# A change to a kernel

A Trainium2 kernel in raw Bass. Each change is traced through the code before it is run; then its result is given, and at the end why.

## The inputs

The reference program's inputs, by name, type and shape:

~~~text
x: float32 [16, 128, 256]
ctx_1024: float32 [16, 128, 256]
mask_Bx1xS2_ik1: int32 [16, 1, 128]
L0_ffn_in_proj_w: float32 [4, 768, 256]
L0_ffn_in_proj_b: float32 [4, 768]
L0_ffn_out_proj_w: float32 [4, 256, 256]
L0_ffn_out_proj_b: float32 [4, 256]
L0_ffn_ln1_w: float32 [4, 256]
L0_ffn_ln1_b: float32 [4, 256]
L0_ffn_lin1_w: float32 [4, 1024, 256]
L0_ffn_lin1_b: float32 [4, 1024]
L0_ffn_lin2_w: float32 [4, 256, 1024]
L0_ffn_lin2_b: float32 [4, 256]
L0_ffn_ln2_w: float32 [4, 256]
L0_ffn_ln2_b: float32 [4, 256]
L0_ffn_gate_w: float32 [4, 256]
L0_ffn_gate_b: float32 [4]
L1_xattn_Wq: float32 [256, 256]
L1_xattn_bq: float32 [256]
L1_xattn_Wk: float32 [256, 256]
L1_xattn_bk: float32 [256]
L1_xattn_Wv: float32 [256, 256]
L1_xattn_bv: float32 [256]
L1_xattn_Wo: float32 [256, 256]
L1_xattn_bo: float32 [256]
L1_ffn_index_b: int32 [512]
L1_ffn_index_t: int32 [512]
L1_ffn_sw1: float32 [128, 256]
L1_ffn_sb1: float32 [128]
L1_ffn_sw2: float32 [128, 256]
L1_ffn_sb2: float32 [128]
L1_ffn_sw3: float32 [256, 128]
L1_ffn_sb3: float32 [256]
L1_ffn_s_ln_g: float32 [128]
L1_ffn_s_ln_b: float32 [128]
L1_ffn_sg_w: float32 [1, 256]
L1_ffn_sg_b: float32 [1]
L1_ffn_eg_w: float32 [8, 256]
L1_ffn_eg_b: float32 [8]
L1_ffn_exp_bias: float32 [8]
L1_ffn_ew1: float32 [8, 128, 256]
L1_ffn_eb1: float32 [8, 128]
L1_ffn_ew2: float32 [8, 128, 256]
L1_ffn_eb2: float32 [8, 128]
L1_ffn_ew3: float32 [8, 256, 128]
L1_ffn_eb3: float32 [8, 256]
L1_ffn_sel_ln_g: float32 [128]
L1_ffn_sel_ln_b: float32 [128]
~~~

## The kernel

This version passes the check below. Parts that the changes do not touch are left out, as marked.

~~~python
import concourse.bass as bass
from concourse import mybir
from contextlib import ExitStack
B, S, D = 16, 128, 256
KC = D // 128
H, HD = 16, 16
E, TOPK = 4, 2
DFF = 1024
FC = DFF // 128
EM, HM, M = 8, 128, 512
MT = M // 128
UNITS = B * TOPK
# ... lines 13 to 68 left out
def encoder_kernel(nc, x_d, ctx_d, mask_d, maskt_d, w_d, wc_d, vec_d, vc_d, b1_d, gw_d, gb_d, sw_d, sv_d, tw_d, tvec_d, tg_d, tb_d,
# ... lines 70 to 76 left out
    with stack:
# ... lines 78 to 128 left out
        mv = sb("mv", [128, 6, 2])
# ... lines 130 to 175 left out
        (a_stats, a_var, a_veps, a_rstd, a_q, a_T, a_hi, a_split, a_s, a_m01, a_neg, a_sm, a_sn, a_max, a_bias,
         a_p, a_pT, a_pTs, a_pv, a_rsum, a_keep, a_x, a_gstats, a_gvar, a_gveps, a_grstd, a_g, a_gm, a_gmean) = (
            sem("a_" + n) for n in ("stats", "var", "veps", "rstd", "q", "T", "hi", "split", "s", "m01", "neg", "sm",
# ... lines 179 to 183 left out
        (y_stats, y_var, y_veps, y_rstd, y_ready, yT_psum, yT_hi, yT_ready) = (
            sem("y_" + n) for n in ("stats", "var", "veps", "rstd", "ready", "T_psum", "T_hi", "T_ready"))
# ... lines 186 to 203 left out
        s_g, s_gst, s_gvar, s_gveps, s_grs, s_gn, s_gg, s_z, s_zT, s_zhi, s_zsplit, s_o, s_sh, s_sum = (
            a_bias, a_gstats, a_gvar, a_gveps, a_grstd, a_p, a_pT, a_pTs, a_pv, a_rsum, a_keep, a_g, a_gm, a_gmean)
# ... lines 206 to 250 left out
        PAIRS = B // 2
        def gate_ps(i):
            k = 2 + 4 * (i % 2) if i < PAIRS - 1 else 3 + 4 * (i % 2)
# ... lines 254 to 257 left out
        def _(sp):
# ... lines 259 to 292 left out
            assert E == PAIRS // 2
            for i in range(PAIRS - 1):
# ... lines 295 to 298 left out
                if i + 3 < PAIRS:
# ... lines 300 to 306 left out
            sp.wait_ge(w_lo_ready, PAIRS * 3)
            sp.wait_ge(w_lo_quarter, PAIRS)
# ... lines 309 to 373 left out
        def _(pe):
# ... lines 375 to 427 left out
            def gate_sums(i):
                n = counts(i)
                slot = 2 + 2 * (i % 2)
                for j in range(2):
# ... lines 432 to 436 left out
                    last.then_inc(a_gm, 1)
# ... lines 438 to 446 left out
            for i in range(PAIRS):
                if i + 1 < PAIRS:
# ... lines 449 to 455 left out
                if i + 1 < PAIRS:
# ... lines 457 to 462 left out
                if i + 2 < PAIRS:
                    dense(i)
            pe.wait_ge(a_gmean, PAIRS * 2 - 6)
            gate_sums(PAIRS - 2)
            pe.wait_ge(y_ready, 1)
            transposed(lambda c: y[:, 128 * c:128 * c + 128], 4, 0, KC).then_inc(yT_psum, 1)
            gate_sums(PAIRS - 1)
# ... lines 470 to 530 left out
            def scores_T(u, causal):
                pe.wait_ge(mT_sb, u + 1)
                if causal:
                    mask_columns(u, (0,))
                pe.wait_ge(qk_split, u + 1)
                for c in range(KC):
                    for s in range(2):
                        terms = ((khm, qh), (khm, ql), (klm, qh), (None, None))
                        for k, (kt, qt) in enumerate(terms):
                            for g in range(4):
                                r = slice(32 * g, 32 * g + 32)
                                lhs = selb[r, 2 * c + s, :] if kt is None else kt[r, c, s, :]
                                rhs = mT[r, :] if qt is None else qt[r, c, :]
                                stop = k == 3 and (not causal or (c == KC - 1 and s == 1))
                                last = mm(att[:, g, 2 * c + s, :], lhs, rhs, start=(not causal and k == 0), stop=stop)
                last.then_inc(st_psum, 1)
# ... lines 547 to 574 left out
            def x1_transposes(u):
                pe.wait_ge(x1_ready, u + 1)
                transposed(lambda c: x1[:, 128 * c:128 * c + 128], 6, 0, KC).then_inc(x1T_psum, 1)
            def hidden(u, half, base, e):
                if half == 1:
                    pe.wait_ge(x1T_split, u + 1)
                elif not isinstance(u, int) or u > 0:
                    pe.wait_ge(res2, u)
                def w(t, c, j):
                    return t[:, ds(base + (W_L1 + 512 * half + 128 * j + c * DFF), 128)]
                for j in range(4):
                    b0 = 512 * half + 128 * j
                    dst = ps[:, 7 - half, 128 * j:128 * j + 128]
                    mm(dst, b1hl[:, b0:b0 + 128], row_of(e), start=True, stop=False)
                    for c in range(KC):
                        mm(dst, w(w_hi, c, j), xh[:, c, :], start=False, stop=False)
                        mm(dst, w(w_hi, c, j), xl[:, c, :], start=False, stop=False)
                        last = mm(dst, w(w_lo, c, j), xh[:, c, :], start=False, stop=(c == KC - 1))
                last.then_inc(h_b if half else h_a, 1)
            def second(u, half, base):
                if half == 1:
                    pe.wait_ge(hl_b, u + 1)
                    pe.wait_ge(hl_a, u + 1)
                j0 = 4 * half
                last = split_products(ps[:, 7, 0:D], lambda j: hh[:, j0 + j, :], lambda j: hl[:, j0 + j, :],
                                      lambda j: w_hi[:, ds(base + (W_L2 + (j0 + j) * D), D)],
                                      lambda j: w_lo[:, ds(base + (W_L2 + (j0 + j) * D), D)],
                                      4, first=(half == 1), final=(half == 0))
                if half == 0:
                    last.then_inc(ff_psum, 1)
            def sh_transposes(b):
                pe.wait_ge(s_y, b + A1)
                transposed(lambda c: t1[:, 128 * c:128 * c + 128], 6, 0, KC).then_inc(s_yT, 1)
            def sh_first(b):
                pe.wait_ge(s_ysplit, b + A1)
                if not isinstance(b, int) or b >= 3:
                    pe.wait_ge(s_sh, b + (A1 - 3))
                split_products(ps[:, 7, 256:256 + 2 * HM], lambda c: xh[:, c, :], lambda c: xl[:, c, :],
                               lambda c: s12_hi[:, 2 * HM * c:2 * HM * c + 2 * HM],
                               lambda c: s12_lo[:, 2 * HM * c:2 * HM * c + 2 * HM], KC).then_inc(s_h, 1)
            def sh_z(b):
                pe.wait_ge(s_z, b + A1)
                transposed(lambda c: h[:, 512:512 + HM], 6, 256, 1).then_inc(s_zT, 1)
            def sh_out(b, follows):
                pe.wait_ge(s_zsplit, b + A1)
                pe.wait_ge(s_hb, follows + A1)
                split_products(ps[:, 7, 0:D], lambda c: hh[:, 0, :], lambda c: hl[:, 0, :],
                               lambda c: s3_hi, lambda c: s3_lo, 1).then_inc(s_o, 1)
            def block(n, slot, ex, kp, next_k=None, fetch=None):
                m, f, g = n + 1, n - 1, n - 2
                causal_n, causal_m = causal(n), causal(m)
                if not isinstance(m, int) or m > 2:
                    pe.wait_ge(hl_b, m - 2)
                projection_v(None if causal_m else ex(1)[0])
                if encodes(g):
                    second(g, 1, ex(-2)[0])
                if attends(n):
                    values(n, slot, 0)
                    values(n, slot, 1)
                if encodes(f):
                    pe.wait_ge(v_sb, m + 1)
                    x1_transposes(f)
                if encodes(g):
                    second(g, 0, ex(-2)[0])
                if fetch is not None:
                    fetch()
                if attends(n):
                    o_rows(n)
                if causal_m:
                    mask_rows(m)
                scores(m, causal_m)
                if kp is not None:
                    pe.wait_ge(qk_split, m + 1)
                    prep(kp, isinstance(kp, int) and kp >= B)
                if encodes(f):
                    hidden(f, 1, *ex(-1))
                if attends(n):
                    o_transposes(n)
                if encodes(f):
                    hidden(f, 0, *ex(-1))
# ... lines 655 to 667 stand in the diff
                if i == 0:
                    pe.wait_ge(pT_b, UNITS + B)
                for c in range(KC):
                    last = mm(ps[:, c, :], t1[:, 128 * c:128 * c + 128], pick[:, i, :], start=(i == 0), stop=(i == 1))
                    if i == 1:
                        last.then_inc(d_xT, 1)
                if i == 0:
                    last.then_inc(d_picked, 1)
            def gathered():
                pe.wait_ge(d_gather, 16 * MT)
                for c in range(KC):
                    for t in range(MT):
                        mm(ps[:, c, 128 * t:128 * t + 128], comb[:, t * 3 * D + 2 * D + 128 * c:t * 3 * D + 2 * D + 128 * c + 128],
                           ident, start=False, stop=False)
            def block_c(b, slot, ex=None):
                n, m = b + UNITS, b + (UNITS + 1)
                more = served(b + 1)
                if more:
                    projection_qk(b + (B + 1), None, E)
                if served(b):
                    values(n, slot, 0)
                if more:
                    mask_rows(m)
                    if b >= 4:
                        pe.wait_ge(s_zsplit, b + (A1 - 4))
                    elif b < 2:
                        pe.wait_ge(hl_b, m - 2)
                    projection_v(None)
                    scores(m, True)
                if served(b):
                    values(n, slot, 1)
                if ex is not None:
                    second(UNITS - 1, 1, ex)
                    second(UNITS - 1, 0, ex)
                if served(b - 4):
                    sh_out(b - 4, b - 2 if served(b - 2) else B - 1)
                if served(b - 1):
                    if more:
                        pe.wait_ge(v_sb, m + 1)
                    sh_transposes(b - 1)
                if served(b):
                    o_rows(n)
                if b == B - 1:
                    picked(0)
                if served(b + 2):
                    pe.wait_ge(qk_split, m + 1)
                    prep(b + (B + 2), True)
                if more:
                    mask_columns(m, (1, 2, 3))
                    shift_transpose(m)
                if served(b):
                    o_transposes(n)
                if more:
                    scores_T(m, True)
                if b == B - 1:
                    out_proj(n, None)
                if served(b - 1):
                    if ex is not None:
                        pe.wait_ge(sw_ready, 2)
                        pe.wait_ge(res2, UNITS)
                    sh_first(b - 1)
                if served(b - 3):
                    sh_z(b - 3)
                if b < B - 1:
                    out_proj(n, None)
            pe.wait_ge(g_words, 1)
            pe.wait_ge(w_lo_ready, PAIRS * 3)
            pe.wait_ge(w_lo_quarter, PAIRS)
            pe.wait_ge(w_hi_ready, PAIRS * 4)
            pe.wait_ge(b1_ready, 4)
            pe.wait_ge(vones_ready, 4)
            words_pe = [word_of(pe, 0)]
            def ex_of(u):
                e = digit(words_pe[u // WORD], u % WORD)
                return e * W_EXP, e
            projection_qk(0, *ex_of(0))
            for n in range(-1, UNITS + 1):
                if n == UNITS - 2:
                    pe.wait_ge(wc_ready, 1)
                fetch = n % WORD == WORD - 4 and n // WORD + 1 < UNITS // WORD
# ... lines 748 to 827 left out
        def _(act):
# ... lines 829 to 863 left out
            for i in range(PAIRS):
                pair_exps(i)
                if i + 1 < PAIRS:
                    both_evict(i + 1)
                probs_evict(i)
                if i + 2 < PAIRS:
# ... lines 870 to 886 left out
            act.wait_ge(w_lo_ready, PAIRS * 3)
            act.wait_ge(w_lo_quarter, PAIRS)
# ... lines 889 to 1031 left out
        def _(dve):
# ... lines 1033 to 1046 left out
            dve.wait_ge(s_shared, 16)
            dve.wait_ge(s_out, 16)
            dve.wait_ge(a_g, 16)
            nc.vector.memset(b1hl[:, :], 0.0).then_inc(b1_zero, 1)
            def tokens_of(i):
                return [x[:, ds(i * (2 * D) + j * D, D)] for j in range(2)]
            def pair_stats(i):
                for j in range(2):
                    stats(tokens_of(i)[j], j, i * 2 + j, a_stats, a_var)
            def pair_tokens(i):
                for j in range(2):
                    dve.wait_ge(a_rstd, i * 2 + (j + 1))
                    if i > 0:
                        dve.wait_ge(a_T, i * 2 + (j - 1))
                    normalized(ya[j][:, :], tokens_of(i)[j], j).then_inc(a_q, 1)
            def masked_keys(c0, c1):
                ts(neg[:, c0:c1], mask_i[:, c0:c1], 0.0, cst[0:PIECES, C_NEG:C_NEG + 1], ALU.is_equal, ALU.mult).then_inc(neg_ready, 8)
            def pair_maxima(i):
                dve.wait_ge(a_s, i * 2 + 2)
                nc.vector.tensor_reduce(mx[:, 0:2], ps[:, 1 + 4 * (i % 2), 0:2 * S].rearrange("p (j s) -> p j s", s=S), AX.X,
                                        ALU.max).then_inc(a_max, 2)
                dve.wait_ge(a_max, i * 2 + 2)
                ts(mx[:, 2:4], mx[:, 0:2], -SCALE_A, None, ALU.mult).then_inc(a_bias, 2)
            def pair_sums(i):
                dve.wait_ge(a_p, i * 2 + 2)
                nc.vector.reciprocal(mx[:, 6:8], mx[:, 4:6]).then_inc(a_rsum, 2)
                dve.wait_ge(a_rsum, i * 2 + 2)
                ts(mx[:, 8:10], mx[:, 6:8], KEEP, None, ALU.mult).then_inc(a_keep, 2)
            def pair_x(i):
                n = [i * 2 + (j + 1) for j in range(2)]
                xb = tokens_of(i)
                dve.wait_ge(a_keep, n[1])
                dve.wait_ge(a_pv, n[1])
                for j in range(2):
                    stt(xb[j], ps[:, 3 + 4 * (i % 2), D * j:D * j + D], mx[:, 8 + j:9 + j], xb[j], ALU.mult, ALU.add).then_inc(a_x, 1)
            def gate_stats(i):
                slot = 2 + 2 * (i % 2)
                for j in range(2):
                    dve.wait_ge(a_x, i * 2 + (j + 1))
                    nc.vector.memset(junk[:, 0:1], 0.0)
                    nc.vector.bn_stats(st[:, 2 + j, :], tokens_of(i)[j]).then_inc(a_gstats, 1)
                    dve.wait_ge(a_gstats, i * 2 + (j + 1))
                    nc.vector.memset(junk[:, 1:2], 0.0)
                    nc.vector.bn_aggr(mv[:, slot + j, :], st[:, 2 + j, :]).then_inc(a_gvar, 1)
            def gate_means(i):
                dve.wait_ge(a_gm, i * 2 + 2)
                cp(gmean[:, :, i * 2:i * 2 + 2].rearrange("p c b -> p b c"), gate_ps(i)).then_inc(a_gmean, 2)
            def gate_centred():
                dve.wait_ge(g_sums, 16)
                for c in range(KC):
                    last = stt(gw[:, c, :], ps[:, 7, 0:E], -1.0 / D, gw[:, c, :], ALU.mult, ALU.add)
                last.then_inc(g_centred, 16)
            def weights_quarter(i):
                dve.wait_ge(w_hi_ready, i * 4 + OWN + 1)
                c0 = i * (4 * QCH) + OWN * QCH
                tt(w_lo[:, c0:c0 + QCH], stage[:, OWN, :], w_hi[:, c0:c0 + QCH], ALU.subtract).then_inc(w_lo_quarter, 1)
            dve.wait_ge(maskt_in, 16)
            ts(m01[:, :], maskt_i[:, :], 0.0, None, ALU.not_equal).then_inc(mask_ready, 16)
            dve.wait_ge(x_in0, 16)
            pair_stats(0)
            pair_tokens(0)
            dve.wait_ge(mask_in, 16)
            masked_keys(0, 2 * S)
            masked_keys(2 * S, B * S)
            dve.wait_ge(x_in1, 16)
            pair_stats(1)
            for i in range(PAIRS):
                if i + 1 < PAIRS:
                    pair_tokens(i + 1)
                pair_maxima(i)
                if i == 0:
                    gate_centred()
                if i > 0:
                    pair_x(i - 1)
                if i >= 3:
                    gate_means(i - 3)
                if i > 0:
                    gate_stats(i - 1)
                pair_sums(i)
                if i + 2 < PAIRS:
# ... lines 1127 to 1133 stand in the diff
                        tt(b1hl[32:32 + NROW, c0:c0 + width], rows_f, b1hl[0:NROW, c0:c0 + width],
                           ALU.subtract).then_inc(b1_ready, 1)
                if i == 4:
                    dve.wait_ge(b1_ready, 4)
                    for slot in range(2):
                        nc.vector.memset(v2[slot][:, :, :], 0.0).then_inc(vones_ready, 1)
                    dve.wait_ge(vones_ready, 2)
# ... lines 1141 to 1149 stand in the diff
            gate_means(PAIRS - 1)
            count = [0]
            def g_link(ins):
                count[0] += 1
                ins.then_inc(g_dve, 1)
                dve.wait_ge(g_dve, count[0])
            dve.wait_ge(g_centred, 16)
            dve.wait_ge(a_gmean, B)
            for c in range(KC):
                last = tt(gprod[:, c, :, :], gmean[:, c, :].rearrange("p (b o) -> p b o", o=1).broadcast_to([128, B, E]),
                          gw[:, c:c + 1, :].broadcast_to([128, B, E]), ALU.mult)
            last.then_inc(g_prod, 1)
            dve.wait_ge(yT_hi, 1)
            tt(ycT_lo[:, 0:KC, :], ps[:, 4, 0:D].rearrange("p (c k) -> p c k", k=128), ycT_hi[:, 0:KC, :],
               ALU.subtract).then_inc(yT_ready, 1)
            dve.wait_ge(g_log, 1)
            def be(k):
                return gl[:, k, :].rearrange("p (b e) -> p b e", e=E)
            def per_b(k):
                return gs[:, k, :].rearrange("p (b o) -> p b o", o=1).broadcast_to([128, B, E])
            def const_e(c0):
                return cst[:, c0:c0 + E].rearrange("p (o e) -> p o e", o=1).broadcast_to([128, B, E])
            gb = gate_b[:, :].rearrange("p (o e) -> p o e", o=1).broadcast_to([128, B, E])
            stt(be(0), ps[:, 5, 0:B * E].rearrange("p (b e) -> p b e", e=E), 1.0 / S, gb, ALU.mult, ALU.add).then_inc(g_fill, 1)
            dve.wait_ge(g_fill, 1)
            picks = chosen[:, :].rearrange("p (b s) -> p b s", s=TOPK)
            slots = gate_w[:, :].rearrange("p (b s) -> p b s", s=TOPK)
            g_link(nc.vector.tensor_reduce(gs[:, 0, :], be(0), AX.X, ALU.max))
            g_link(tt(be(1), be(0), per_b(0), ALU.subtract))
            g_link(tt(be(3), be(0), per_b(0), ALU.is_equal))
            g_link(tt(be(4), be(3), const_e(C_RNK4), ALU.mult))
            g_link(nc.vector.tensor_reduce(gs[:, 1, :], be(4), AX.X, ALU.max))
            ts(picks[:, :, 0], gs[:, 1, :], -1.0, float(E), ALU.mult, ALU.add)
            g_link(tt(be(5), be(4), per_b(1), ALU.is_equal))
            g_link(stt(be(8), be(5), -3.0e38, be(0), ALU.mult, ALU.add))
            g_link(nc.vector.tensor_reduce(gs[:, 2, :], be(8), AX.X, ALU.max))
            g_link(tt(be(6), be(8), per_b(2), ALU.is_equal))
            g_link(tt(be(7), be(6), const_e(C_RNK4), ALU.mult))
            g_link(nc.vector.tensor_reduce(gs[:, 3, :], be(7), AX.X, ALU.max))
            ts(picks[:, :, 1], gs[:, 3, :], -1.0, float(E), ALU.mult, ALU.add).then_inc(g_ready, 1)
            dve.wait_ge(g_ready, 1)
            digits = gl[:, 6, 0:UNITS].rearrange("p (g k) -> p g k", k=WORD)
            g_link(tt(digits, chosen[:, :].rearrange("p (g k) -> p g k", k=WORD),
                      cst[:, C_POW:C_POW + WORD].rearrange("p (o k) -> p o k", o=1).broadcast_to(
                          [128, UNITS // WORD, WORD]), ALU.mult))
            g_link(nc.vector.tensor_reduce(gs[:, 7, 0:UNITS // WORD], digits, AX.X, ALU.add))
            cp(words[:, :], gs[:, 7, 0:UNITS // WORD]).then_inc(g_words, 1)
            g_link(tt(be(9), be(7), per_b(3), ALU.is_equal))
            dve.wait_ge(g_exp, 1)
            g_link(nc.vector.tensor_reduce(gs[:, 4, :], be(2), AX.X, ALU.add))
            g_link(nc.vector.reciprocal(slots[:, :, 0], gs[:, 4, :]))
            g_link(tt(be(11), be(2), be(9), ALU.mult))
            g_link(nc.vector.tensor_reduce(gs[:, 5, :], be(11), AX.X, ALU.add))
            g_link(tt(slots[:, :, 1], gs[:, 5, :], slots[:, :, 0], ALU.mult))
            def y_stats_of(xb, k):
                stats(xb, 0, k, y_stats, y_var)
            def y_of(xb, k, used):
                dve.wait_ge(y_rstd, k + 1)
                if used is not None:
                    dve.wait_ge(yT_psum, k)
                    dve.wait_ge(ybo_ready, used)
                normalized(y[:, :], xb, 0).then_inc(y_ready, 1)
            def y_low(k, n):
                dve.wait_ge(yT_hi, k + 1)
                tt(ycT_lo[:, 0:n, :], ps[:, 4, 0:128 * n].rearrange("p (c k) -> p c k", k=128), ycT_hi[:, 0:n, :],
                   ALU.subtract).then_inc(yT_ready, 1)
            def bias_v(u, slot, bias):
                dve.wait_ge(v_psum, u + 1)
                if not isinstance(u, int) or u > 1:
                    dve.wait_ge(oT_psum, u - 1)
                tt(v2[slot][:, :, 0:HD], ps[:, 6, 0:D].rearrange("p (h d) -> p h d", d=HD),
                   bias.rearrange("p (h d) -> p h d", d=HD), ALU.add).then_inc(v_sb, 1)
            def qk_low(u):
                dve.wait_ge(qkT_hi, u + 1)
                tt(ql[:, :, :], ps[:, 4, 0:D].rearrange("p (c k) -> p c k", k=128), qh[:, :, :], ALU.subtract)
                kk = ps[:, 4, D:2 * D].rearrange("p (c k) -> p c k", k=128)
                for s in range(2):
                    last = stt(klm[:, :, s, :], kk, mask_eo[s], khm[:, :, s, :], ALU.mult, ALU.subtract)
                last.then_inc(qk_split, 1)
            def maxima(u):
# ... lines 1230 to 1564 left out
                dve.wait_ge(d_e, D1 + t)
                link(stt(hD[:, 0:HM], de[:, HM * (t % 2):HM * (t % 2) + HM], 1.0, h12[:, 0:HM], ALU.add, ALU.mult))
                link(stt(hD[:, 2 * HM:3 * HM], hD[:, 0:HM], 0.5, h12[:, HM:2 * HM], ALU.mult, ALU.mult))
                link(nc.vector.bn_stats(st[:, 2, :], hD[:, 2 * HM:3 * HM]))
                nc.vector.bn_aggr(mv[:, 2, :], st[:, 2, :]).then_inc(d_var, 1)
            def gated_norm(t):
                dve.wait_ge(d_rstd, D1 + t)
                normalized(hD[:, 3 * HM:4 * HM], hD[:, 2 * HM:3 * HM], 2).then_inc(d_gn, 1)
            def mask_z(t):
                dve.wait_ge(d_zhi, D1 + t)
                tt(zT[:, t % 2, 1, :], ps[:, 4 + t % 2, 0:HM], zT[:, t % 2, 0, :], ALU.subtract).then_inc(d_zsplit, 1)
                dve.wait_ge(d_zsplit, D1 + t)
                oh = ohb[:, t, :, :].rearrange("p e (o k) -> p e o k", o=1)
                tt(zm[:, t % 2], zT[:, t % 2, :, :].rearrange("p (o c) k -> p o c k", o=1).broadcast_to([128, EM, 2, 128]),
                   oh.broadcast_to([128, EM, 2, 128]), ALU.mult).then_inc(d_zm, 1)
            def final(t):
                shared = (t2, sum_odd)[t % 2]
                if t == 0:
                    dve.wait_ge(d_gshared, 16 * MT)
                link(stt(shared[:, :], comb[:, t * 3 * D + D:t * 3 * D + 2 * D], dsm[:, 4, t:t + 1],
                         comb[:, t * 3 * D:t * 3 * D + D], ALU.mult, ALU.add))
                dve.wait_ge(d_o, D1 + t)
                stt(finD[:, t * D:(t + 1) * D], ps[:, 2 + t % 2, 0:D], dsm[:, 5, t:t + 1], shared[:, :],
                    ALU.mult, ALU.add).then_inc(d_fin, 1)
            mask_half(0)
            mask_half(1)
            sh_sum(B - 3)
            mask_tokens(1)
            sh_zlow(B - 2)
            sh_gnorm(B - 1)
            weights_of_two()
            for t in range(2):
                last_of_equal(t)
            sh_sum(B - 2)
            sh_zlow(B - 1)
            mask_tokens(2)
            gated(0)
            gated_norm(0)
            sh_sum(B - 1)
            mask_tokens(3)
            gated(1)
            mask_z(0)
            gated_norm(1)
            last_of_equal(2)
            gated(2)
            mask_z(1)
            gated_norm(2)
            last_of_equal(3)
            stored_rows()
            for step_of, t in ((gated, 3), (mask_z, 2),
                               (gated_norm, 3), (final, 0), (mask_z, 3), (final, 1), (final, 2), (final, 3)):
                step_of(t)
        @block.gpsimd
        def _(pool):
            tt = nc.gpsimd.tensor_tensor
            def rstd(i, n, var, veps, done):
                pool.wait_ge(var, n)
                tt(rs[:, i, :], mv[:, i, 1:2], cst[:, C_EPS:C_EPS + 1], ALU.add).then_inc(veps, 1)
                pool.wait_ge(veps, n)
                tt(rs[:, i, :], rs[:, i, :], halves, ALU.pow).then_inc(done, 1)
            pool.wait_ge(cst_in, 16)
            def both(col):
                return col.rearrange("p (a o) -> p a o", o=1).broadcast_to([128, 2, 1])
            def pair_roots(i):
                pool.wait_ge(a_var, i * 2 + 2)
                tt(rs[:, 0:2, :], mv[:, 0:2, 1:2], both(cst[:, C_EPS:C_EPS + 1]), ALU.add).then_inc(a_veps, 2)
                pool.wait_ge(a_veps, i * 2 + 2)
                tt(rs[:, 0:2, :], rs[:, 0:2, :], both(halves), ALU.pow).then_inc(a_rstd, 2)
            def gate_roots(i):
                pool.wait_ge(a_gvar, i * 2 + 2)
                slot = 2 + 2 * (i % 2)
                tt(rs[:, slot:slot + 2, :], mv[:, slot:slot + 2, 1:2], both(cst[:, C_EPS:C_EPS + 1]),
                   ALU.add).then_inc(a_gveps, 2)
                pool.wait_ge(a_gveps, i * 2 + 2)
                tt(rs[:, slot:slot + 2, :], rs[:, slot:slot + 2, :], both(halves), ALU.pow).then_inc(a_grstd, 2)
            def weights_low(i, q):
                pool.wait_ge(w_hi_ready, i * 4 + (q + 1))
                w0 = i * (4 * QCH) + q * QCH
                for c in range(0, QCH, LOW):
                    last = tt(w_lo[:, ds(w0 + c, LOW)], stage[:, q, c:c + LOW], w_hi[:, ds(w0 + c, LOW)], ALU.subtract)
# ... lines 1645 to 1661 stand in the diff
                last = tt(wc_lo[:, c:c + LOWC], wc_raw[:, c:c + LOWC], wc_hi[:, c:c + LOWC], ALU.subtract)
            last.then_inc(wc_ready, 1)
            pool.wait_ge(sw_hi, 2)
            for c in range(0, KC * 2 * HM, LOWC):
                last = tt(s12_lo[:, c:c + LOWC], s12_raw[:, c:c + LOWC], s12_hi[:, c:c + LOWC], ALU.subtract)
            last.then_inc(sw_ready, 1)
            tt(s3_lo, s3_raw, s3_hi, ALU.subtract).then_inc(sw_ready, 1)
            def at(b):
                return x[:, ds(b * D, D)]
            def y_root(k):
                rstd(0, k + 1, y_var, y_veps, y_rstd)
            def y_bias(u, k, slot, base):
                if not isinstance(u, int) or u > 1:
                    pool.wait_ge(res1, u - 1)
                pool.wait_ge(y_ready, k + 1)
                tt(ybo[:, slot, :], y[:, :], vec[:, ds(base + V_OUT, D)], ALU.add).then_inc(ybo_ready, 1)
            def x_bias(b, slot):
                pool.wait_ge(res1, b + (UNITS - 1))
                pool.wait_ge(x_acc, b * 2 + 2)
                tt(ybo[:, slot, :], at(b), vc[:, VC_O:VC_O + D], ALU.add).then_inc(ybo_ready, 1)
            def affine1(u, base):
                pool.wait_ge(l1_xn, u + 1)
                tt(x1[:, :], x1[:, :], vec[:, ds(base + V_G1, D)], ALU.mult).then_inc(l1_g, 1)
                pool.wait_ge(l1_g, u + 1)
                tt(x1[:, :], x1[:, :], vec[:, ds(base + V_B1, D)], ALU.add).then_inc(x1_ready, 1)
            def x1_bias(u, slot, base):
                pool.wait_ge(x1_ready, u + 1)
                if not isinstance(u, int) or u > 1:
                    pool.wait_ge(res2, u - 1)
                tt(x1b2[slot], x1[:, :], vec[:, ds(base + V_L2, D)], ALU.add).then_inc(x1b_ready, 1)
            def affine2(u, base):
                pool.wait_ge(l2_xn, u + 1)
                tt(y2[:, :], y2[:, :], vec[:, ds(base + V_G2, D)], ALU.mult).then_inc(l2_g, 1)
                pool.wait_ge(l2_g, u + 1)
                tt(y2[:, :], y2[:, :], vec[:, ds(base + V_B2, D)], ALU.add).then_inc(y2_ready, 1)
            def block(n, slot, ex, kp, km):
                m, f = n + 1, n - 1
                if encodes(f):
                    rstd(1, n, l1_var, l1_veps, l1_rstd)
                if kp is not None:
                    y_root(kp)
                if causal(m):
                    x_bias(m - UNITS, 1 - slot)
                else:
                    y_bias(m, km, 1 - slot, ex(1))
                if encodes(f):
                    affine1(f, ex(-1))
                    x1_bias(f, 1 - slot, ex(-1))
                if encodes(n - 3):
                    rstd(2, n - 2, l2_var, l2_veps, l2_rstd)
                    affine2(n - 3, ex(-3))
            def tw(c, j):
                pool.wait_ge(tw_hi, c + 1)
                tt(w_lo[:, ds(c * TCH, TCH)], tstage[:, j, :], w_hi[:, ds(c * TCH, TCH)], ALU.subtract).then_inc(tw_lo, 1)
            def sh_affine(b):
                pool.wait_ge(s_gn, b + A1)
                if not isinstance(b, int) or b > 0:
                    pool.wait_ge(s_zT, b + (A1 - 1))
                tt(h[:, 512:512 + HM], h[:, 640:640 + HM], vc[:, VC_SG:VC_SG + HM], ALU.mult).then_inc(s_gg, 1)
                pool.wait_ge(s_gg, b + A1)
                tt(h[:, 512:512 + HM], h[:, 512:512 + HM], vc[:, VC_SB:VC_SB + HM], ALU.add).then_inc(s_z, 1)
            def sh_sum(b):
                pool.wait_ge(s_sh, b + A1)
                pool.wait_ge(s_out, b * 16 + 16)
                tt(fin[:, :], acc[:, :], at(b), ALU.add).then_inc(s_sum, 1)
            def block_c(b, slot, ex=None, weights=False, tokens=False):
                n = b + UNITS
                if served(b - 1):
                    rstd(1, b + (A1 - 1), s_var, s_veps, s_rstd)
                if served(b + 1):
                    x_bias(b + 1, 1 - slot)
                if ex is not None:
                    rstd(2, n - 2, l2_var, l2_veps, l2_rstd)
                    affine2(n - 3, ex)
                if served(b - 3):
                    rstd(3, b + (A1 - 3), s_gvar, s_gveps, s_grs)
                    sh_affine(b - 3)
                if tokens:
                    pool.wait_ge(s_ytok, 16 + 16 * (B - 2))
                    pool.wait_ge(d_zeros, 16 + 32)
# ... lines 1742 to 1773 left out
            rstd(1, B - 1 + A1, s_var, s_veps, s_rstd)
            for b in (B - 3, B - 2):
                rstd(3, b + A1, s_gvar, s_gveps, s_grs)
                sh_affine(b)
                sh_sum(b - 1)
            rstd(3, B - 1 + A1, s_gvar, s_gveps, s_grs)
# ... lines 1780 to 1782 left out
            for t in range(MT):
                rstd(2, t + D1, d_var, d_veps, d_rstd)
# ... lines 1785 to 1882 left out
~~~

## The check

Each version is built for the chip and then run in the instruction-level simulator with its race detector on. The run must end, and the outputs must be finite and agree with the reference within bounds. A version can fail by a data race, a semaphore race, a deadlock, NaN or inf, wrong values, a read of memory that it has not written, or a refusal by the build. The simulator fills memory that was never written with NaN and refuses most reads of bytes that still belong to an earlier tile.

## Change 1, to the kernel above

~~~diff
--- before.py
+++ after.py
@@ -655,13 +655,16 @@
                 shift_transpose(m)
                 if attends(n):
                     out_proj(n, None if causal_n else ex(0)[0])
+                if n < 0:
+                    scores_T(m, False)
                 if next_k is not None:
                     pe.wait_ge(qk_split, m + 1)
                     base, e = (None, E) if causal(n + 2) else ex(2)
                     projection_qk(next_k, base, e)
                 if causal_m:
                     mask_columns(m, (1, 2, 3))
-                scores_T(m, causal_m)
+                if n >= 0:
+                    scores_T(m, causal_m)
             def picked(i):
                 pe.wait_ge(s_y, B - 2 + i + A1)
                 pe.wait_ge(d_pick, 1 + i + 1)
@@ -1127,7 +1130,8 @@
                     if i == 0:
                         dve.wait_ge(x_in2, 16)
                     pair_stats(i + 2)
-                weights_quarter(i)
+                if i + 1 < PAIRS:
+                    weights_quarter(i)
                 if i == 3:
                     dve.wait_ge(b1_hi, 1)
                     for c0, width, rows_f in b1f:
@@ -1141,9 +1145,11 @@
                     for slot in range(2):
                         nc.vector.memset(v2[slot][:, :, HD:HD + 1], 1.0).then_inc(vones_ready, 1)
             stats(x[:, 0:D], 0, 0, y_stats, y_var)
+            pair_x(PAIRS - 1)
+            dve.wait_ge(a_gveps, 2 * PAIRS - 4)
+            gate_stats(PAIRS - 1)
             gate_means(PAIRS - 3)
-            pair_x(PAIRS - 1)
-            gate_stats(PAIRS - 1)
+            weights_quarter(PAIRS - 1)
             dve.wait_ge(y_rstd, 1)
             normalized(y[:, :], x[:, 0:D], 0).then_inc(y_ready, 1)
             gate_means(PAIRS - 2)
@@ -1645,17 +1651,21 @@
                 last.then_inc(w_lo_ready, 1)
             pair_roots(0)
             pair_roots(1)
-            for i in range(PAIRS):
+            for i in range(PAIRS - 1):
                 weights_low(i, 0)
                 if i + 2 < PAIRS:
                     pair_roots(i + 2)
                 weights_low(i, 2)
                 if i > 0:
                     gate_roots(i - 1)
-                if i == PAIRS - 1:
-                    rstd(0, 1, y_var, y_veps, y_rstd)
-                    gate_roots(i)
                 weights_low(i, 3)
+            gate_roots(PAIRS - 2)
+            rstd(0, 1, y_var, y_veps, y_rstd)
+            pool.wait_ge(a_gm, 2 * PAIRS - 4)
+            gate_roots(PAIRS - 1)
+            weights_low(PAIRS - 1, 0)
+            weights_low(PAIRS - 1, 2)
+            weights_low(PAIRS - 1, 3)
             pool.wait_ge(g_ready, 1)
             pool.wait_ge(wc_hi_ready, 1)
             for c in range(0, W_CAUS, LOWC):
~~~

### Trace

1. The diff, in order.
 - PE `block`: `scores_T(m, False)` moves ahead of `projection_qk(next_k, ...)` when `n < 0`. It touches `att`, `mT_sb`, `qk_split`, `st_psum`.
 - DVE pair loop: `weights_quarter(i)` is skipped at `i = 7` (`w_lo`, `stage`, `w_hi`, `w_lo_quarter`).
 - DVE tail: the order becomes `pair_x(7)`, wait `a_gveps >= 12`, `gate_stats(7)`, `gate_means(5)`, `weights_quarter(7)`. It touches `mv` slots 4 and 5, `st`, banks 6 and 7, `gmean`.
 - Pool: the loop covers 0 to 6. Then come `gate_roots(6)`, `rstd(0, 1, ...)`, wait `a_gm >= 12`, `gate_roots(7)` and `weights_low(7, 0/2/3)`. It touches `rs`, `mv`, `w_lo`, `w_lo_ready`.

2. PE, `n = -1`, `m = 0`. `range(-1, UNITS + 1)` gives exactly one trip with `n < 0`. The old call there was `scores_T(0, causal_m)`. `causal_n` and `causal_m` are taken for units -1 and 0, so False is the same value provided unit 0 is not causal. `projection_qk(0, *ex_of(0))` uses expert weights for unit 0, which fits. All other trips take the `n >= 0` call, so `st_psum` still gets one increment per unit.

3. Does the early `scores_T(0)` overwrite scores still being read? It opens with `pe.wait_ge(mT_sb, 1)` and `pe.wait_ge(qk_split, 1)`, the same waits as before. `qh`, `ql` and `klm` for unit 0 are covered by `qk_split >= 1`, since `qk_low` increments it on its last stt. Projection 1 has not been issued when these reads are issued, so unit 0's operands cannot yet have been replaced. The accumulation groups also remain whole: for each (c, s) and g, `start` is set at k = 0 and the four terms finish before the next (c, s). One group per bank-sized g is open at a time, and the Trainium skill's PSUM page says `first_mm` clears only its own bank and quadrants. No data fault follows.

4. Can it deadlock? PE now waits for `mT_sb >= 1` before it issues projection 1. That closes a cycle only if the engine that evicts the transposed shift first waits for projection 1's PSUM. `shift_transpose(m)` was and is issued before projection 1, and `block_c` likewise has `shift_transpose(m)` before `scores_T(m, True)`. The eviction loops of ACT and DVE for this trip are left out. The printed lines show no cycle, but this edge stays unproved.

5. DVE `gate_stats(7)`: slot = 2 + 2*1 = 4, so `bn_aggr` writes `mv[:, 4:6]`. The last reader is `gate_roots(5)`, also slot 4, in its add with `then_inc(a_gveps, 2)`. The old cover was `gate_means(5)` placed first. Is the replacement count right? `gate_roots(0..5)` give 6*2 = 12, and `2 * PAIRS - 4` = 12. The add signals on its own completion and the following pow does not read `mv`. The WAR on `mv` closes on `dve.wait_ge(a_gveps, 2 * PAIRS - 4)`. Pool reaches 12 at its loop trip 6, ahead of anything that needs `gate_stats(7)`.

6. Pool `gate_roots(7)` writes `rs[:, 4:6]`, which PE `gate_sums(5)` reads. Once DVE no longer passes `gate_means(5)` first, `a_gvar >= 16` carries no ordering with that read. The new `pool.wait_ge(a_gm, 2 * PAIRS - 4)` is 12. `gate_sums` increments `a_gm` once per j, so 12 means pairs 0 to 5 are complete. Closed.
 `gate_roots(6)` writes `rs[:, 2:4]`, read by `gate_sums(4)`. It waits `a_gvar >= 14` from `gate_stats(6)` at DVE trip 7, which comes after `gate_means(4)` with `a_gm >= 10`. That chain is unchanged.

7. Pool `rstd(0, 1, ...)` writes `rs[:, 0]`. Its `y_var >= 1` comes from `stats(x[:, 0:D], ...)` after the DVE loop, hence after `pair_tokens(7)` at trip 6. `mv[:, 0]` has the same cover. `both` reads in `pair_roots(7)` occur at Pool trip 5. The two Pool adds and pows are separated by the `y_veps` and `a_gveps` waits, so the skill's warning about consecutive Pool instructions is met.

8. `gate_means(5)` now follows `pair_x(7)`. It reads `gate_ps(5)`, k = 2 + 4 = 6, while `pair_x(7)` reads bank 3 + 4 = 7. Could PE need `a_gmean = 12` before it gives `a_pv = 16`? Inside the loop, at trip i + 1, DVE does `pair_x(i)` first and `gate_means(i - 2)` afterwards. A PE requirement of that form would already deadlock at i = 5 or 6. The tail wait is also only `pe.wait_ge(a_gmean, PAIRS * 2 - 6)` = 10, given by `gate_means(4)` at trip 7. The new tail therefore has the loop's order. `gate_sums(6)` goes to bank 2, last used by `gate_sums(4)`, covered by that wait of 10. `gate_sums(7)` goes to `gate_ps(7)`, k = 3 + 4 = 7, which `pair_x(7)` has read. Its rstd comes from `gate_roots(7)`, after `gate_stats(7)`, which waits `a_x` 16. The `gate_sums` wait lines are left out but not altered.

9. Is bank 6 rewritten before the delayed `gate_means(5)` read? PE's later users of bank 6 follow `pe.wait_ge(w_lo_quarter, PAIRS)`. The eighth quarter is now `weights_quarter(7)`, after `gate_means(5)` on DVE. Closed.

10. `weights_quarter(7)`: waits `w_hi_ready >= 28 + OWN + 1` and writes its own quarter. Pool writes q = 0, 2, 3, so OWN is 1 and nothing overlaps. The count is still 8. SP, PE and ACT each wait `w_lo_quarter >= PAIRS`, so reuse of `stage` stays covered. Pool's own later work waits `g_ready`, which DVE gives after this quarter.

11. `weights_low(7, ...)`: `w_lo_ready` reaches 7*3 + 3 = 24, as waited. The loads of `stage` for rounds 1 to 7 are issued in `range(PAIRS - 1)` on SP, and those can need only low parts of rounds up to 6, which Pool and, for the `OWN` quarter, DVE still do in their loops. No load awaits round 7 until after the 24.

12. Wait chain of the tail. Pool `gate_roots(6)` needs DVE trip 7; DVE trip 7 needs ACT and PE pair work, not Pool round 7. `y_var` comes next on DVE. `a_gm >= 12` needs PE `gate_sums(5)`, whose roots are Pool trip 6. `gate_roots(7)` needs `gate_stats(7)`, which needs `pair_x(7)` and `a_pv` 16, from PE and the ACT loop. ACT waits on `w_lo_ready` only after `probs_evict(7)`. PE then waits `y_ready`, which needs `y_rstd`, already issued on Pool before the `a_gm` wait, and `weights_quarter(7)`, which needs ACT's `w_hi`. Before the change DVE awaited that same `w_hi` count even earlier. The chain ends without a cycle.

13. Semaphores: `a_gm` and `a_gveps` are later renamed `s_sh` and `s_gveps`. Their totals are unchanged at 16 each, and the new waits of 12 are met by a single producer each, PE and Pool. `a_gstats` and `a_gvar` still end at 16.

14. Weighing: the riskiest new accesses are `gate_stats(7)` on `mv[:, 4:6]` and `gate_roots(7)` on `rs[:, 4:6]`, closed by the `a_gveps` wait of 12 and the `a_gm` wait of 12. What remains is the unseen eviction order behind `mT_sb` in the first trip, a possible deadlock with no printed line in its support. The forecast is a pass.

Verdict before the run: it passes the check (chance of passing: 83 in 100).

### Result

The version passed the check. It also gave the right result on a Trainium2 chip.

## Why change 1 passed

A near version failed with a data race:

~~~text
RaceCondition: Single-core race (core 0)
WRITE(mv) without proper synchronization with prior op READ(mv) which is Pool instruction #72, but this WRITE is only synchronized with Pool instructions through #67.
Prior Instruction I-26606 :  PL TensorTensor out=[dt.float32@rs_set+4:[[6, 128], [1, 2]]] in=[dt.float32@mv_set+9:[[12, 128], [2, 2]], dt.float32@cst_set+151:[[163, 128], [0, 2], [1, 1]]] op=AluOpType.add  update:S[a_gveps]+=2
Current Instruction I-22932 : DVE BNStatsAggregate out=[dt.float32@mv_set+8:[[12, 128], [1, 2]]] in=[dt.float32@st_set+12:[[24, 128], [1, 6]]]  update:S[a_gvar]++1
~~~

From that version to this one:

~~~diff
--- before.py
+++ after.py
@@ -1147,4 +1147,5 @@
             stats(x[:, 0:D], 0, 0, y_stats, y_var)
             pair_x(PAIRS - 1)
+            dve.wait_ge(a_gveps, 2 * PAIRS - 4)
             gate_stats(PAIRS - 1)
             gate_means(PAIRS - 3)
@@ -1661,4 +1662,5 @@
             gate_roots(PAIRS - 2)
             rstd(0, 1, y_var, y_veps, y_rstd)
+            pool.wait_ge(a_gm, 2 * PAIRS - 4)
             gate_roots(PAIRS - 1)
             weights_low(PAIRS - 1, 0)
~~~

The easiest place to break is `gate_stats(PAIRS - 1)`. Its pair is 7, so the slot is 2 + 2*1 = 4 and `bn_aggr` writes `mv[:, 4, :]`, then `mv[:, 5, :]`. `gate_roots(5)` reads the same two slots in its add. Before the change `gate_means(PAIRS - 3)` stood first. It waited for `a_gm` to reach 12, which follows the roots of pair 5. The change moves it behind the statistics, and `dve.wait_ge(a_gveps, 2 * PAIRS - 4)` takes over: pairs 0 to 5 give 6*2 = 12, each raised by the add that reads `mv`.

The near version lacks that wait. Its message shows the DVE write at `mv_set+8` (slot 4, two floats per slot) against a Pool add reading from `mv_set+9` in two steps of 2, which are the variances of slots 4 and 5, with `update:S[a_gveps]+=2`. The message gives no pair index; pair 5 is the likely reader. The deciding rule comes from the message and code: a write must be ordered after another engine's earlier read.

The second wait, `pool.wait_ge(a_gm, 2 * PAIRS - 4)`, keeps the roots of pair 7 off `rs` slots that the sums of pair 5 likely still need. Its absence alone was not run, and the PE operands are left out.

The trace in hindsight. The forecast was right. Step 5 decided it: slot 4, the add of pair 5 as last reader, and 6*2 = 12 all recount correctly, and the near version's message confirms the hazard on `mv`. Step 6's count of 12 on `a_gm` is also right, but that PE reads `rs` rests on left-out lines. Steps 4, 11 and 12 leaned on left-out ACT, SP or PE lines; the pass settles the doubt in step 4 about a cycle through `mT_sb`, and the load order assumed in step 11 caused no reported race. The passing version has both of the waits that the near version lacks.

To carry over. When a wait-bearing call such as `gate_means` is moved behind a write into alternating slots, find the last read of that slot on each other engine and check that a remaining or new wait covers it.
